# A change to a kernel

A Trainium2 kernel in raw Bass. Each change is traced through the code before it is run; then its result is given, and at the end why.

## The inputs

From the reference program:

~~~python
kernel_name = 'mk_decoder_postln_d2_seqx_r8_a964a9'
~~~

The reference program's inputs, by name, type and shape:

~~~text
x: float32 [16, 128, 128]
ctx_1024: float32 [16, 128, 128]
mask_Bx1xSxS2_if1: int32 [16, 1, 128, 128]
L0_attn_Wq: float32 [128, 128]
L0_attn_bq: float32 [128]
L0_attn_Wk: float32 [128, 128]
L0_attn_bk: float32 [128]
L0_attn_Wv: float32 [128, 128]
L0_attn_bv: float32 [128]
L0_attn_Wp: float32 [128, 128]
L0_attn_bp: float32 [128]
L0_attn_bias_table: float32 [249, 16]
L0_attn_temperature: float32 [1]
L0_xattn_Wq: float32 [128, 128]
L0_xattn_bq: float32 [128]
L0_xattn_Wk: float32 [128, 128]
L0_xattn_bk: float32 [128]
L0_xattn_Wv: float32 [128, 128]
L0_xattn_bv: float32 [128]
L0_xattn_We: float32 [128, 256]
L0_xattn_be: float32 [128]
L0_ffn_routers: float32 [4, 128, 16]
L0_ffn_W1: float32 [16, 128, 512]
L0_ffn_W2: float32 [16, 512, 128]
L1_attn_Wq: float32 [128, 128]
L1_attn_Wk: float32 [128, 128]
L1_attn_Wv: float32 [128, 128]
L1_attn_Wo: float32 [128, 128]
L1_xattn_Wq: float32 [128, 128]
L1_xattn_Wk: float32 [128, 128]
L1_xattn_Wv: float32 [128, 128]
L1_xattn_Wo: float32 [128, 128]
L1_xattn_bo: float32 [128]
L1_ffn_w1: float32 [512, 128]
L1_ffn_conv_w: float32 [512, 1, 3]
L1_ffn_conv_b: float32 [512]
L1_ffn_w2: float32 [128, 512]
~~~

## The kernel

This version passes the check below. Parts that the changes do not touch are left out, as marked.

~~~python
from contextlib import ExitStack
import concourse.bass as bass
from concourse import mybir
F32 = mybir.dt.float32
BF16 = mybir.dt.bfloat16
I32 = mybir.dt.int32
ALU = mybir.AluOpType
ACT = mybir.ActivationFunctionType
AX = mybir.AxisListType
P = 128
D = 128
NSEQ = 16
H = 16
HD = D // H
CB = 4
CT = CB * P
NCH = NSEQ // CB
NIT = NCH // 2
QUADS = H // 4
E = 16
FF = 512
FC = FF // P
# ... lines 23 to 25 left out
MAGIC = 1.5 * 2.0 ** 23
# ... lines 27 to 30 left out
def decoder(nc, a, out):
    ctx = ExitStack()
    with ctx:
        def sb(name, shape, dt=F32):
            return ctx.enter_context(nc.sbuf_tensor(name, shape, dt))
        def sem(name):
            return ctx.enter_context(nc.semaphore(name))
# ... lines 38 to 47 left out
        big = sb("big", [P, 16384])
# ... lines 49 to 52 left out
        scratch_e = sb("scratch_e", [P, 4096])
# ... lines 54 to 66 left out
        xc = [chunks[:, n, :].rearrange("p (b d) -> p b d", b=CB) for n in range(3)]
# ... lines 68 to 78 left out
        zt = [sb(f"zt{p}", [P, CB, D]) for p in range(2)]
        xo = [sb(f"xo{p}", [P, CB, D]) for p in range(2)]
# ... lines 81 to 84 left out
        f1t = sb("f1t", [P, FF], BF16)
        f2t = sb("f2t", [P, FC, D], BF16)
        ident = sb("ident", [P, P])
        ident_b = sb("ident_b", [P, P], BF16)
# ... lines 89 to 97 left out
        conv_w = sb("conv_w", [P, FC, 3])
        conv_b = sb("conv_b", [P, FC])
# ... lines 100 to 105 left out
        stats = sb("stats", [P, NSEQ, 6])
        lnv = sb("lnv", [P, 4, NSEQ])
        tab = sb("tab", [P, 2, H])
        small = sb("small", [P, 16, NSEQ])
        WT_X, WT_A1, WT_O1, WT_A2, WT_O2 = 0, 5, 8, 9, 12
        bank = [ctx.enter_context(nc.psum_tensor(f"bank{n}", [P, 1024], F32)) for n in range(4)]
        def pb(n):
            return bank[n // 2][:, 512 * (n % 2):512 * (n % 2) + 512]
# ... lines 114 to 158 left out
        b_ready = [sem(f"bank{b}_filled") for b in range(8)]
        b_free = [sem(f"bank{b}_read") for b in range(8)]
        g_x_loaded = sem2("g_x_loaded")
        g_c_loaded = sem2("g_c_loaded")
        g_ln_done = sem2("g_ln_done")
        g_x_stored = sem2("g_x_stored")
# ... lines 165 to 170 stand in the diff
        hq_made = sem("hq_made")
        moe_loaded = sem("moe_loaded")
        w1_loaded = sem("w1_loaded")
        w2_loaded = sem("w2_loaded")
        xturn_ready = sem("xturn_ready")
# ... lines 176 to 207 left out
        def looped(eng, link, body, count, steps):
            start = link.base + link.n
            with eng.Fori(0, count, 1) as i:
                link.base, link.n = start + i * steps, 0
                body(i)
# ... lines 213 to 220 stand in the diff
            return ap.rearrange("p (b d) -> p b d", b=4)
        def over(ap, n):
            return ap.unsqueeze(1).broadcast_to([P, n, ap.shape[1]])
        def along(ap, n):
            return ap.unsqueeze(2).broadcast_to([P, ap.shape[1], n])
        def weights_of(s):
            base = (0, WT_A1, WT_A2)[s]
            src = w0 if s == 0 else wt
            return [src[:, base + n, :] for n in range(4)]
        BUILD = (("q", "k", "v"), ("x", "q", "k", "v"), ("x", "q", "k", "v"))
        WHEN = {"x": (0, 1), "q": (1, 0), "k": (1, 1), "v": (2, 0)}
        def nbuild(s, c, what):
            return sum(NCH * len(BUILD[k]) for k in range(s)) + len(BUILD[s]) * c + BUILD[s].index(what)
        def build_at(s, t, half, build):
            c, m = t // CB + 1, t % CB
            for what in BUILD[s]:
                if c < NCH and WHEN[what] == (m, half):
                    build(s, c, what)
        def attn_sp(sp, s, src, dst):
            turned = (a["x_T"], None, a["ctx_T"])[s]
            def load(c):
                n, p = NCH * s + c, c % 2
                if c >= 3:
                    sp.wait_ge(z_made, CB * (n - 2))
                sp.dma_start(xc[c % 3], src[CT * c:CT * c + CT, :].rearrange("(b t) d -> t b d", b=CB)).then_inc(
                    x_loaded[p], 16)
                if s != 1:
                    if c >= 2:
                        sp.wait_ge(build_ready, nbuild(s, c - 2, "v") + 1)
                    sp.dma_start((xt if s == 0 else ct)[p], turned[:, CT * c:CT * c + CT]).then_inc(t_loaded[p], 16)
            def restack(c):
                n, p = NCH * s + c, c % 2
# ... lines 253 to 268 left out
            def store(c):
                n, p = NCH * s + c, c % 2
                sp.wait_ge(ln_done[p], n // 2 + 1)
                sp.dma_start(dst[CT * c:CT * c + CT, :].rearrange("(b t) d -> t b d", b=CB), xo[p][:, :, :]).then_inc(
# ... lines 273 to 284 left out
            for p in range(2):
                sp.wait_ge(x_stored[p], 16 * NIT * (s + 1))
        def build_pe(pe, s, c, what):
# ... lines 288 to 299 left out
            elif what == "k":
                if s == 2:
                    pe.wait_ge(t_loaded[p], 16 * (NIT + c // 2) + 16)
# ... lines 303 to 308 left out
        def build_act(act, s, c, what):
            n, p = NCH * s + c, c % 2
            if what == "x":
                act.wait_ge(build_ready, nbuild(s, c, what) + 1)
                act.copy(xt[p], pb(6)).then_inc(build_free, 1)
            elif what != "v":
# ... lines 315 to 318 left out
                act.activation(qkp[:, p, w, 0, :], pb(6), ACT.Identity, bias=abias[:, 2 * s + w:2 * s + w + 1]).then_inc(
                    part1_made, 1)
        def build_dve(dve, s, c, what):
# ... lines 322 to 334 left out
            elif what != "x":
# ... lines 336 to 339 left out
                dve.scalar_tensor_tensor(rest[p][w][:, :], pb(6), abias[:, 2 * s + w:2 * s + w + 1],
                                         qkp[:, p, w, 0, :], ALU.add, ALU.subtract).then_inc(build_free, 1)
        def attn_pool(pool, s):
            for c in range(NCH):
                n, p = NCH * s + c, c % 2
                for w in range(2):
# ... lines 346 to 350 left out
                    pool.tensor_tensor(qkp[:, p, w, 2, :], rest[p][w][:, :], qkp[:, p, w, 1, :],
                                       ALU.subtract).then_inc(parts_made[p], 1)
                if s != 1:
                    pool.wait_ge(x_loaded[p], 16 * (n // 2) + 16)
                    pool.tensor_tensor(xc[c % 3], xc[c % 3], over(row_bias[:, s, :], CB), ALU.add).then_inc(
                        bias_added, 1)
        def attn_pe(pe, s):
            wo = weights_of(s)[3]
            base = NSEQ * s
            def scores(g, half):
# ... lines 361 to 363 left out
                for b in range(2):
                    dst = bank[0][:, 512 * b:512 * b + 512]
# ... lines 366 to 380 left out
            def scores_t(g, half):
# ... lines 382 to 384 left out
                for b in range(2):
                    dst = bank[1][:, 512 * b:512 * b + 512]
# ... lines 387 to 405 left out
            for t in range(NSEQ + 4):
# ... lines 407 to 415 left out
                if 0 <= t - 4 < NSEQ:
# ... lines 417 to 421 left out
                    pe.transpose(pb(7)[:, 0:P], onorm[:, :], ident[:, :]).then_inc(oh_ready, 1)
# ... lines 423 to 426 left out
                if 0 <= t - 4 < NSEQ:
                    g = base + t - 4
                    pe.wait_ge(oh_made, g + 1)
                    pe.matmul(pb(7)[:, 0:D], oh[:, :], wo, start=True, stop=True).then_inc(proj_ready, 1)
# ... lines 431 to 439 left out
                if t < NSEQ:
# ... lines 441 to 445 left out
                    pe.transpose(pb(7).bitcast(BF16)[:, 0:P], nparts[:, :], ident_b[:, :]).then_inc(mt_ready, 1)
# ... lines 447 to 459 left out
        def attn_act(act, s):
            base = NSEQ * s
            def exp_of(g, half):
# ... lines 463 to 465 left out
                act.activation(probs[g % 2][:, 1024 * half:1024 * half + 1024], bank[1][:, :], ACT.Exp,
                               scale=score_scale[:, s:s + 1]).then_inc(exp_done, 1)
            for what in BUILD[s]:
                build_act(act, s, 0, what)
            for t in range(NSEQ + 4):
# ... lines 471 to 473 left out
                if 0 <= t - 4 < NSEQ:
# ... lines 475 to 478 left out
                    act.copy(oh[:, :], pb(7)[:, 0:P]).then_inc(oh_made, 1)
# ... lines 480 to 482 left out
                if 0 <= t - 2 < NSEQ:
# ... lines 484 to 487 left out
                    act.copy(osb[g % 2][:, :], pb(4)).then_inc(o_copied, 1)
# ... lines 489 to 514 left out
        def layernorm(dve, link, z, n, dst):
            ln_begin(dve, link, n)
            ln_newton(dve, link, n)
            return ln_scale(dve, link, z, n, dst)
        LN_STEPS = 10 + 9
        def attn_dve(dve, link, s):
# ... lines 521 to 527 left out
            for t in range(NSEQ + 4):
# ... lines 529 to 533 left out
                if t < NSEQ:
# ... lines 535 to 539 left out
                    dve.tensor_tensor(nparts[:, 2 * H:3 * H], nrest[:, :], nparts[:, H:2 * H],
                                      ALU.subtract).then_inc(nm_ready, 1)
                if 0 <= t - 4 < NSEQ:
                    g, c, j = base + t - 4, (t - 4) // CB, (t - 4) % CB
                    dve.wait_ge(proj_ready, g + 1)
                    if s != 1 and j == 0:
                        dve.wait_ge(bias_added, NCH * (1 if s == 2 else 0) + c + 1)
                    dve.tensor_tensor(zt[c % 2][:, j, :], pb(7)[:, 0:D], xc[c % 3][:, j, :], ALU.add).then_inc(
# ... lines 548 to 550 left out
                if 0 <= t - 3 < NSEQ:
# ... lines 552 to 557 left out
                    dve.tensor_tensor(onorm[:, :].rearrange("p (h d) -> p h d", h=H), ot[:, :, 0:HD],
                                      along(rden[:, :], HD), ALU.mult).then_inc(on_ready, 1)
                build_at(s, t, 1, lambda *b: build_dve(dve, *b))
                if t < NSEQ:
# ... lines 562 to 566 left out
                    dve.tensor_tensor(mexp, over(mt_sb[:, :], H), m48[:, :, :], ALU.mult).then_inc(mexp_ready, 1)
# ... lines 568 to 573 left out
        def scale_chunk(dve, link, s, c):
# ... lines 575 to 577 left out
            ln_scale(dve, link, zt[p], CB, xo[p]).then_inc(ln_done[p], 1)
# ... lines 579 to 584 left out
        def prep_sp(sp):
            def load(dst, src):
                sp.dma_start(dst, src).then_inc(front_loaded, 16)
# ... lines 588 to 610 left out
        def prep_act(act):
            late_n = [0]
            def late(dst, src):
                late_n[0] += 1
                act.dma_start(dst, src).then_inc(late_loaded, 16)
# ... lines 616 to 634 left out
        def prep_pool(pool):
# ... lines 636 to 649 left out
            diagonal(ident[:, :], [[-1, P]], 0, 1).then_inc(const_made, 1)
            pool.memset(ones[:, :], 1.0).then_inc(const_made, 1)
            diagonal(ident_b[:, :], [[-1, P]], 0, 1).then_inc(const_made, 1)
# ... lines 653 to 658 left out
            pool.memset(big[:, 0:8192], 0.0).then_inc(zeroed_pool, 1)
# ... lines 660 to 674 left out
        def prep_dve(dve, link):
            dve.memset(big[:, 8192:16384], 0.0).then_inc(zeroed_dve, 1)
# ... lines 677 to 686 left out
            link(dve.tensor_tensor(rowsr, rows32, rows_b[:, 0, :, :], ALU.subtract))
            dve.tensor_copy(rows_b[:, 1, :, :], rowsr).then_inc(rows_made, 1)
            dve.wait_ge(rows_made, 2)
            dve.tensor_tensor(rows_b[:, 2, :, :], rowsr, rows_b[:, 1, :, :], ALU.subtract).then_inc(rows_made, 1)
            dve.wait_ge(front_loaded, 16 * FRONT)
            link(dve.tensor_scalar(score_scale[:, 0:1], score_scale[:, 0:1], 0.1, 10.0, ALU.max, ALU.min))
            link(dve.tensor_scalar(score_scale[:, 0:1], score_scale[:, 0:1], float(D) ** 0.5, None, ALU.mult))
            link(dve.reciprocal(score_scale[:, 0:1], score_scale[:, 0:1]))
            dve.wait_ge(late_loaded, 16 * LATE)
            for n, f in enumerate((f1nat, f2nat)):
                dve.tensor_reduce(wsc[:, n:n + 1], f, AX.X, ALU.add, apply_absolute_value=True).then_inc(abs_made, 1)
            dve.wait_ge(abs_total, 1)
            link(dve.tensor_scalar(wsc[:, 2:4], pb(6)[:, 0:2], 1.0 / (D * FF), 1e-5, ALU.mult, ALU.max))
            link(dve.reciprocal(wsc[:, 4:6], wsc[:, 2:4]))
            for n, (f, t) in enumerate(((f1nat, f1t[:, :]), (f2nat, f2t[:, :, :].rearrange("p c d -> p (c d)")))):
                link(dve.tensor_scalar(f, f, wsc[:, 4 + n:5 + n], MAGIC, ALU.mult, ALU.add))
                link(dve.tensor_scalar(f, f, MAGIC, 1.0, ALU.subtract, ALU.min))
# ... lines 704 to 706 left out
        XSCALE = float(D) ** -0.5
        def xattn_sp(sp, src, dst):
            for i in range(NIT):
                for p in range(2):
                    c = 2 * i + p
                    if i:
                        sp.wait_ge(g_ln_done[p], i)
                    sp.dma_start(xc[p], src[CT * c:CT * c + CT, :].rearrange("(b t) d -> t b d", b=CB)).then_inc(
                        g_x_loaded[p], 16)
                    sp.dma_start(ct[p], a["ctx_T"][:, CT * c:CT * c + CT]).then_inc(g_c_loaded[p], 16)
                for p in range(2):
                    c = 2 * i + p
                    sp.wait_ge(g_ln_done[p], i + 1)
                    sp.dma_start(dst[CT * c:CT * c + CT, :].rearrange("(b t) d -> t b d", b=CB), xo[p][:, :, :]).then_inc(
                        g_x_stored[p], 16)
            for p in range(2):
                sp.wait_ge(g_x_stored[p], 16 * NIT)
# ... lines 724 to 765 stand in the diff
                                   start=True, stop=True, skip_group_check=True)
# ... lines 767 to 779 stand in the diff
                    ins = act.activation(p_tok[:, P * j:P * j + P], pb(7)[:, P * j:P * j + P], ACT.Exp,
                                         bias=small[:, 0, j:j + 1], scale=XSCALE, accum_out=small[:, 1, j:j + 1])
# ... lines 782 to 805 stand in the diff
                layernorm(dve, link, zt[p], CB, xo[p]).then_inc(g_ln_done[p], 1)
        XATTN_STEPS = 2 * (1 + 1 + CB - 1 + CB + LN_STEPS + CB - 1)
        xt_all = scratch_e[:, 0:2048]
        tmps = scratch_e[:, 2048:4096].rearrange("p (n m) -> p n m", n=8)
        shift_sb, exp_sb, cand_sb, cnt_sb, cum_sb, base_sb, rank_sb = (tmps[:, n, :] for n in range(7))
# ... lines 811 to 817 left out
        xsT_sb = [qkp32[:, 4 * FF + 2 * D + D * u:4 * FF + 2 * D + D * u + D] for u in range(2)]
# ... lines 819 to 827 left out
        def moe_sp(sp, src, dst):
            sp.dma_start(tok_x, src.rearrange("(b t) d -> t b d", b=NSEQ)).then_inc(moe_loaded, 16)
            sp.dma_start(w1_sb.rearrange("p (e f) -> p e f", e=E), a["L0_ffn_W1"].rearrange("e d f -> d e f")).then_inc(w1_loaded, 16)
            sp.dma_start(w2_sb.rearrange("p (e c d) -> p e c d", e=E, c=FC),
                         a["L0_ffn_W2"].rearrange("e (c p) d -> p e c d", p=P)).then_inc(w2_loaded, 16)
            def store(l, j0, j1):
                sp.wait_ge(y_made, NB * l + j1)
                sp.dma_start(slots_y[P * j0:P * j1, :].rearrange("(b p) d -> p b d", p=P),
                             ys_sb[:, D * j0:D * j1].rearrange("p (b d) -> p b d", d=D)).then_inc(y_stored, 16)
            for l in range(NL):
                sp.wait_ge(scattered, 16 * NSEQ * (l + 1))
                for g, (j0, j1) in enumerate(GROUPS):
                    if g >= 2:
                        sp.wait_ge(xsT_ready, NB * l + GRP * (g - 1))
                    sp.dma_start(xs_sb[g % 2][:, 0:D * (j1 - j0)].rearrange("p (b d) -> p b d", d=D),
# ... lines 843 to 849 left out
            sp.dma_start(dst.rearrange("(b t) d -> t b d", b=NSEQ), tok_x).then_inc(moe_stored, 16)
            sp.wait_ge(moe_stored, 16)
        def moe_pool(pool):
# ... lines 853 to 859 left out
            pool.tensor_scalar(iota_e64, iota_e, 64.0, None, ALU.add).then_inc(pool_step, 1)
# ... lines 861 to 863 left out
            pool.memset(small[:, SEG1, :], 1.0).then_inc(pool_step, 1)
# ... lines 865 to 896 left out
        def moe_pe(pe, l):
# ... lines 898 to 917 left out
            def turn_x(j, m, u, k):
                if k is not None:
                    pe.wait_ge(xs_loaded, 16 * (len(GROUPS) * l + k + 1))
                pe.wait_ge(xsT_made, NB * l + j - 1 if not isinstance(j, int) or j > 0 else NB * l)
                pe.transpose(pb(u)[:, 0:P], xs_sb[m // GRP][:, D * (m % GRP):D * (m % GRP) + D], ident[:, :]).then_inc(xsT_ready, 1)
            def hidden(j, u):
                e = offset(j)
                pe.wait_ge(xsT_made, NB * l + j + 1)
                pe.wait_ge(h_made, NB * l + j - 1 if not isinstance(j, int) or j > 0 else NB * l)
                pe.matmul(pb(2 + u), xsT_sb[u], w1_sb[:, bass.ds(e, FF)], start=True, stop=True).then_inc(h_ready, 1)
            def turn_h(j, u):
                pe.wait_ge(h_made, NB * l + j + 1)
                pe.wait_ge(hT_made, NB * l + j - 1 if not isinstance(j, int) or j > 0 else NB * l)
# ... lines 931 to 933 left out
            def out_rows(j, u):
                e = offset(j)
                pe.wait_ge(hT_made, NB * l + j + 1)
                pe.wait_ge(y_made, NB * l + j - 1 if not isinstance(j, int) or j > 0 else NB * l)
# ... lines 938 to 955 left out
        def moe_act(act, l):
            for g in (0, 2):
                act.wait_ge(xturn_ready, 4 * l + g + 1)
                act.copy(xt_all[:, 512 * g:512 * g + 512], pb(g)).then_inc(xturn_a, 1)
            act.wait_ge(shifted, l + 1)
            act.activation(exp_sb, shift_sb, ACT.Exp).then_inc(expd, 1)
            def step(j, m, k=None):
                u = m % 2
                known = isinstance(j, int)
                if not known or 0 <= j - 1 < NB:
                    act.wait_ge(h_ready, NB * l + j)
                    act.activation(h_sb[1 - u], pb(2 + 1 - u), ACT.Silu).then_inc(h_made, 1)
                if not known or 0 <= j - 3 < NB:
                    act.wait_ge(y_ready, NB * l + j - 2)
                    act.copy(ys_sb[:, bass.ds((j - 3) * D, D)], pb(6 + 1 - u)[:, 0:D]).then_inc(y_made, 1)
            block_steps(act, step)
        def moe_dve(dve, link, l):
# ... lines 973 to 979 left out
            dve.tensor_tensor(te(shift_sb), logits, along(sm[:, LMAX, :], E), ALU.subtract).then_inc(shifted, 1)
            dve.wait_ge(expd, l + 1)
            link(dve.tensor_reduce(sm[:, EMAX, :], te(exp_sb), AX.X, ALU.max))
            link(dve.tensor_reduce(sm[:, ESUM, :], te(exp_sb), AX.X, ALU.add))
            link(dve.reciprocal(sm[:, EREC, :], sm[:, ESUM, :]))
            link(dve.tensor_tensor(sm[:, WSEL, :], sm[:, EMAX, :], sm[:, EREC, :], ALU.mult))
            link(dve.tensor_tensor(te(cand_sb), te(exp_sb), along(sm[:, EMAX, :], E), ALU.is_equal))
            link(dve.scalar_tensor_tensor(cand_sb, cand_sb, -64.0, iota_e64, ALU.mult, ALU.add))
            link(dve.tensor_reduce(sm[:, IDX, :], te(cand_sb), AX.X, ALU.min))
# ... lines 989 to 991 left out
            link(dve.tensor_tensor_scan(cum_sb, seg, cnt_sb, 0.0, ALU.mult, ALU.add))
            link(dve.tensor_scalar(sm[:, NEXP, :], et(cum_sb)[:, :, NSEQ - 1], 1.0 / P,
                                   (P - 1) / P - 0.5 + 0.5 / P, ALU.mult, ALU.add))
            link(dve.tensor_scalar(sm[:, NEXP, :], sm[:, NEXP, :], MAGIC, None, ALU.add))
            link(dve.tensor_scalar(sm[:, BLK, :], sm[:, NEXP, :], MAGIC, None, ALU.subtract))
            link(dve.tensor_tensor_scan(sm[:, BEND, :], sm[:, SEG1, :], sm[:, BLK, :], 0.0, ALU.mult, ALU.add))
            link(dve.tensor_tensor(sm[:, BSTART, :], sm[:, BEND, :], sm[:, BLK, :], ALU.subtract))
            link(dve.tensor_tensor(base_sb, cum_sb, cnt_sb, ALU.subtract))
            link(dve.scalar_tensor_tensor(et(base_sb), along(sm[:, BSTART, :], NSEQ), float(P), et(base_sb),
                                          ALU.mult, ALU.add))
            link(dve.tensor_tensor(te(rank_sb), te(pb(5)[:, 0:NSEQ * E]), et(base_sb).rearrange("p e t -> p t e"),
                                   ALU.add))
            link(dve.tensor_tensor(rank_sb, rank_sb, onehot_b, ALU.mult))
            link(dve.tensor_reduce(sm[:, POS, :], te(rank_sb), AX.X, ALU.add))
            dve.tensor_copy(posi, sm[:, POS, :]).then_inc(pos_ready, 1)
            link(dve.tensor_tensor(te(cmp_sb[:, :]), over(sm[:, BEND, :], NB), along(blocks_f, E), ALU.is_le))
            link(dve.tensor_reduce(bexp, te(cmp_sb[:, :]), AX.X, ALU.add))
            link(dve.tensor_scalar(bexp, bexp, float(E - 1), float(FF), ALU.min, ALU.mult))
            dve.tensor_copy(boff, bexp).then_inc(block_ready, 1)
            def step(j, m, k=None):
                u = m % 2
                known = isinstance(j, int)
# ... lines 1014 to 1020 left out
            for g in range(4):
                dve.wait_ge(gathered[g], 16 * 4 * (l + 1))
                ins = dve.tensor_tensor(tok_x[:, 4 * g:4 * g + 4, :], tok_y[:, 4 * g:4 * g + 4, :],
                                        along(sm[:, WSEL, 4 * g:4 * g + 4], D), ALU.mult)
            ins.then_inc(tok_made, 1)
        MOE_STEPS = 8 + 12 + 3
        def moe_end_dve(dve, link):
            link(dve.tensor_tensor(tok_in, tok_in, tok_x, ALU.add))
            for t in range(NSEQ):
                link(dve.bn_stats(stats[:, t, :], tok_in[:, t, :]))
            layernorm(dve, link, tok_in, NSEQ, tok_x).then_inc(moe_ln, 1)
        hp = [scratch_b[:, 528 * c:528 * c + 520].rearrange("p (b t) -> p b t", b=CB) for c in range(FC)]
        xq_f = scratch_b[:, 2112:2624]
        diag = scratch_b[:, 2624:3136]
        inv_rows = scratch_b[:, 3136:3648]
# ... lines 1036 to 1169 stand in the diff
            attn_sp(sp, 0, x_stage[0], x_stage[1])
            xattn_sp(sp, x_stage[1], x_stage[2])
            moe_sp(sp, x_stage[2], x_stage[3])
            attn_sp(sp, 1, x_stage[3], x_stage[4])
            sp.dma_start(mask_int.rearrange("q (b k) -> q b k", b=NSEQ),
# ... lines 1175 to 1178 left out
        def _(pe):
# ... lines 1180 to 1184 left out
            with pe.Fori(0, NIT, 1) as i:
                xattn_pe(pe, i)
            pe.wait_ge(moe_loaded, 16)
            with pe.Fori(0, NL, 1) as l:
                moe_pe(pe, l)
# ... lines 1190 to 1197 stand in the diff
            act.wait_ge(prep_done, 2)
            act.wait_ge(rows_stored, 16 * 3)
            act.wait_ge(const_made, CONSTS)
            attn_act(act, 0)
            with act.Fori(0, NIT, 1) as i:
                xattn_act(act, i)
            with act.Fori(0, NL, 1) as l:
# ... lines 1205 to 1212 stand in the diff
            pool.wait_ge(front_loaded, 16 * FRONT)
            attn_pool(pool, 0)
            moe_pool(pool)
            pool.wait_ge(moe_ln, 1)
            pool.memset(big[:, 0:8192], 0.0).then_inc(zeroed_pool, 1)
# ... lines 1218 to 1220 left out
        def _(dve):
# ... lines 1222 to 1225 left out
            looped(dve, link, lambda i: xattn_dve(dve, link, i), NIT, XATTN_STEPS)
# ... lines 1227 to 1229 left out
            looped(dve, link, lambda l: moe_dve(dve, link, l), NL, MOE_STEPS)
            dve.wait_ge(tok_made, NL)
            moe_end_dve(dve, link)
            dve.memset(big[:, 8192:16384], 0.0).then_inc(zeroed_dve, 1)
            attn_dve(dve, link, 1)
            dve.wait_ge(mask_loaded, 16)
            dve.tensor_scalar(mask_neg.rearrange("p b k -> p (b k)"), mask_int, 0.0, NEG, ALU.is_equal,
                              ALU.mult).then_inc(mask_made, 1)
# ... lines 1238 to 1244 stand in the diff
        "L0_xattn_bq", "L0_xattn_bk", "L0_xattn_bv", "L0_xattn_be", "L0_ffn_routers", "L0_ffn_W1", "L0_ffn_W2",
        "L1_xattn_bo", "L1_ffn_conv_w", "L1_ffn_conv_b"]
_TURNED = {"x_T": "x", "ctx_T": "ctx_1024"}
for _name in ("L0_xattn_Wq", "L0_xattn_Wk", "L0_xattn_Wv", "L0_xattn_We", "L1_attn_Wq", "L1_attn_Wk", "L1_attn_Wv",
              "L1_attn_Wo", "L1_xattn_Wq", "L1_xattn_Wk", "L1_xattn_Wv", "L1_xattn_Wo", "L1_ffn_w1", "L1_ffn_w2"):
    _TURNED[_name + "_T"] = _name
def kernel(**inputs):
# ... lines 1252 to 1263 left out
    out = nc.dram_tensor("out_0", (NSEQ, P, D), F32, kind="ExternalOutput").ap()
# ... lines 1265 to 1267 left out
~~~

## The check

Each version is built for the chip and then run in the instruction-level simulator with its race detector on. The run must end, and the outputs must be finite and agree with the reference within bounds. A version can fail by a data race, a semaphore race, a deadlock, NaN or inf, wrong values, a read of memory that it has not written, or a refusal by the build. The simulator fills memory that was never written with NaN and refuses most reads of bytes that still belong to an earlier tile.

## Change 1, to the kernel above

~~~diff
--- before.py
+++ after.py
@@ -165,6 +165,7 @@
         nbias_ready = sem("nbias_ready")
         p_made = sem("p_made")
         xq_made = sem("xq_made")
+        tap_made = sem("tap_made")
         conv_made = sem("conv_made")
         silu_made = sem("silu_made")
         qscale_made = sem("qscale_made")
@@ -213,8 +214,8 @@
                 assert link.n == steps, (body, link.n, steps)
             link.base, link.n = start + count * steps, 0
         UB = [[2, 1, 1, 1, 1, 1, 1, 1], [1, 1, 2, 2, 2, 2, 4, 4]]
-        def ub(b, stage, i, p, k=0):
-            return (2 * NIT * UB[0][b] if stage else 0) + (2 * i + p) * UB[stage][b] + k
+        def ub(b, i, p, k=0):
+            return (2 * i + p) * UB[0][b] + k
         def heads(ap):
             return ap.rearrange("p (h q) -> p h q", q=P)
         def four(ap):
@@ -724,42 +725,42 @@
         def xattn_pe(pe, i):
             for p in range(2):
                 def fill(b, k=0):
-                    pe.wait_ge(b_free[b], ub(b, 0, i, p, k))
+                    pe.wait_ge(b_free[b], ub(b, i, p, k))
                 pe.wait_ge(g_x_loaded[p], 16 * i + 16)
                 fill(0)
                 for j in range(CB):
                     mm = pe.transpose(pb(0)[:, P * j:P * j + P], xc[p][:, j, :], ident[:, :])
                 mm.then_inc(b_ready[0], 1)
                 pe.wait_ge(g_c_loaded[p], 16 * i + 16)
-                pe.wait_ge(b_free[0], ub(0, 0, i, p) + 1)
+                pe.wait_ge(b_free[0], ub(0, i, p) + 1)
                 fill(2)
                 pe.matmul(pb(2), wt[:, WT_X, :], xt[p], start=True, stop=True).then_inc(b_ready[2], 1)
                 fill(3)
                 pe.matmul(pb(3), wt[:, WT_X + 1, :], ct[p], start=True, stop=True).then_inc(b_ready[3], 1)
                 fill(4)
                 pe.matmul(pb(4), wt[:, WT_X + 2, :], ct[p], start=True, stop=True).then_inc(b_ready[4], 1)
-                pe.wait_ge(b_free[2], ub(2, 0, i, p) + 1)
+                pe.wait_ge(b_free[2], ub(2, i, p) + 1)
                 fill(5)
                 pe.matmul(pb(5), wt[:, WT_X + 3, :], q_t, start=True, stop=False)
-                pe.wait_ge(b_free[3], ub(3, 0, i, p) + 1)
+                pe.wait_ge(b_free[3], ub(3, i, p) + 1)
                 pe.matmul(pb(5), wt[:, WT_X + 4, :], k_t, start=False, stop=True).then_inc(b_ready[5], 1)
-                pe.wait_ge(b_free[4], ub(4, 0, i, p) + 1)
+                pe.wait_ge(b_free[4], ub(4, i, p) + 1)
                 fill(6)
                 for j in range(CB):
                     mm = pe.transpose(pb(6)[:, P * j:P * j + P], v_t[:, P * j:P * j + P], ident[:, :])
                 mm.then_inc(b_ready[6], 1)
-                pe.wait_ge(b_free[5], ub(5, 0, i, p) + 1)
+                pe.wait_ge(b_free[5], ub(5, i, p) + 1)
                 fill(7)
                 for j in range(CB):
                     mm = pe.matmul(pb(7)[:, P * j:P * j + P], ent_t[:, P * j:P * j + P], v_t[:, P * j:P * j + P],
                                    start=True, stop=True, skip_group_check=True)
                 mm.then_inc(b_ready[7], 1)
-                pe.wait_ge(b_free[7], ub(7, 0, i, p) + 1)
+                pe.wait_ge(b_free[7], ub(7, i, p) + 1)
                 for j in range(CB):
                     mm = pe.transpose(pb(0)[:, P * j:P * j + P], p_tok[:, P * j:P * j + P], ident[:, :])
                 mm.then_inc(b_ready[0], 1)
-                pe.wait_ge(b_free[0], ub(0, 0, i, p, 1) + 1)
-                pe.wait_ge(b_free[6], ub(6, 0, i, p) + 1)
+                pe.wait_ge(b_free[0], ub(0, i, p, 1) + 1)
+                pe.wait_ge(b_free[6], ub(6, i, p) + 1)
                 fill(1)
                 for j in range(CB):
                     mm = pe.matmul(pb(1)[:, P * j:P * j + P], p_t[:, P * j:P * j + P], v_tok[:, P * j:P * j + P],
@@ -767,13 +768,13 @@
                 mm.then_inc(b_ready[1], 1)
         def xattn_act(act, i):
             for p in range(2):
-                act.wait_ge(b_ready[0], ub(0, 0, i, p) + 1)
+                act.wait_ge(b_ready[0], ub(0, i, p) + 1)
                 act.copy(xt[p], pb(0)).then_inc(b_free[0], 1)
-                act.wait_ge(b_ready[2], ub(2, 0, i, p) + 1)
+                act.wait_ge(b_ready[2], ub(2, i, p) + 1)
                 act.activation(q_t, pb(2), ACT.Identity, bias=xbias[:, 0:1]).then_inc(b_free[2], 1)
-                act.wait_ge(b_ready[4], ub(4, 0, i, p) + 1)
+                act.wait_ge(b_ready[4], ub(4, i, p) + 1)
                 act.activation(v_t, pb(4), ACT.Identity, bias=xbias[:, 2:3]).then_inc(b_free[4], 1)
-                act.wait_ge(b_ready[5], ub(5, 0, i, p) + 1)
+                act.wait_ge(b_ready[5], ub(5, i, p) + 1)
                 act.activation(ent_t, pb(5), ACT.Tanh, bias=xbias[:, 3:4]).then_inc(b_free[5], 1)
                 act.wait_ge(nbias_ready, 2 * i + p + 1)
                 for j in range(CB):
@@ -782,24 +783,24 @@
                 ins.then_inc(b_free[7], 1)
         def xattn_dve(dve, link, i):
             for p in range(2):
-                dve.wait_ge(b_ready[3], ub(3, 0, i, p) + 1)
+                dve.wait_ge(b_ready[3], ub(3, i, p) + 1)
                 dve.tensor_scalar(k_t, pb(3), xbias[:, 1:2], None, ALU.add).then_inc(b_free[3], 1)
-                dve.wait_ge(b_ready[6], ub(6, 0, i, p) + 1)
+                dve.wait_ge(b_ready[6], ub(6, i, p) + 1)
                 dve.tensor_copy(v_tok, pb(6)).then_inc(b_free[6], 1)
-                dve.wait_ge(b_ready[7], ub(7, 0, i, p) + 1)
+                dve.wait_ge(b_ready[7], ub(7, i, p) + 1)
                 link(dve.tensor_reduce(small[:, 0, 0:CB], four(pb(7)), AX.X, ALU.max, negate=True))
                 dve.tensor_scalar(small[:, 0, 0:CB], small[:, 0, 0:CB], XSCALE, None, ALU.mult).then_inc(nbias_ready, 1)
-                dve.wait_ge(b_ready[0], ub(0, 0, i, p, 1) + 1)
+                dve.wait_ge(b_ready[0], ub(0, i, p, 1) + 1)
                 dve.tensor_copy(p_t[:, :], pb(0)).then_inc(b_free[0], 1)
                 link(dve.reciprocal(small[:, 2, 0:CB], small[:, 1, 0:CB]))
-                dve.wait_ge(b_ready[1], ub(1, 0, i, p) + 1)
+                dve.wait_ge(b_ready[1], ub(1, i, p) + 1)
                 for j in range(CB):
                     ins = dve.scalar_tensor_tensor(zt[p][:, j, :], pb(1)[:, P * j:P * j + P], small[:, 2, j:j + 1],
                                                    xc[p][:, j, :], ALU.mult, ALU.add)
                     if j < CB - 1:
                         link(ins)
                 ins.then_inc(b_free[1], 1)
-                dve.wait_ge(b_free[1], ub(1, 0, i, p) + 1)
+                dve.wait_ge(b_free[1], ub(1, i, p) + 1)
                 for j in range(CB):
                     link(dve.bn_stats(stats[:, j, :], zt[p][:, j, :]))
                 dve.wait_ge(g_x_stored[p], 16 * i)
@@ -1036,134 +1037,164 @@
         hc = [scratch_b[:, 3648 + 512 * n:4160 + 512 * n] for n in range(2)]
         q_f = [scratch_b[:, 4672 + 512 * n:5184 + 512 * n] for n in range(2)]
         magic_t = scratch_b[:, 5700:5701]
-        hs = scratch_e[:, 0:2048].rearrange("p (c t) -> p c t", c=FC)
+        hs = [big[:, 2048 * n:2048 * n + 2048].rearrange("p (c t) -> p c t", c=FC) for n in range(2)]
         xq_b = scratch_e[:, 2048:2304].bitcast(BF16)
         xqT_b = scratch_e[:, 2304:2560].bitcast(BF16)
         hq_b = [scratch_e[:, 2560 + 256 * n:2816 + 256 * n].bitcast(BF16) for n in range(2)]
         hqT_b = [scratch_e[:, 3072 + 256 * n:3328 + 256 * n].bitcast(BF16) for n in range(2)]
+        def fb(b, n, k=0):
+            return NCH * UB[0][b] + n * UB[1][b] + k
         def ffn_sp(sp, src, dst):
-            for i in range(NIT):
-                for p in range(2):
-                    c = 2 * i + p
-                    if i:
-                        sp.wait_ge(g_ln_done[p], NIT + i)
-                    sp.dma_start(xc[p], src[CT * c:CT * c + CT, :].rearrange("(b t) d -> t b d", b=CB)).then_inc(
-                        g_x_loaded[p], 16)
-                for p in range(2):
-                    c = 2 * i + p
-                    sp.wait_ge(g_ln_done[p], NIT + i + 1)
-                    sp.dma_start(dst[CT * c:CT * c + CT, :].rearrange("(b t) d -> t b d", b=CB), xo[p][:, :, :]).then_inc(
-                        g_x_stored[p], 16)
+            def load(c):
+                if c >= 2:
+                    sp.wait_ge(xq_made, c - 1)
+                if c >= 3:
+                    sp.wait_ge(b_free[7], fb(7, c - 2))
+                sp.dma_start(xc[c % 3], src[CT * c:CT * c + CT, :].rearrange("(b t) d -> t b d", b=CB)).then_inc(
+                    g_x_loaded[c % 2], 16)
+            load(0)
+            load(1)
+            for c in range(NCH):
+                if c + 2 < NCH:
+                    load(c + 2)
+                sp.wait_ge(g_ln_done[c % 2], NIT + c // 2 + 1)
+                sp.dma_start(dst[CT * c:CT * c + CT, :].rearrange("(b t) d -> t b d", b=CB),
+                             xo[c % 2][:, :, :]).then_inc(g_x_stored[c % 2], 16)
             for p in range(2):
                 sp.wait_ge(g_x_stored[p], 16 * 2 * NIT)
-        def ffn_pe(pe, i):
-            for p in range(2):
-                n = 2 * i + p
-                def fill(b, k=0):
-                    pe.wait_ge(b_free[b], ub(b, 1, i, p, k))
+        def ffn_pe(pe):
+            def turn(k):
+                n, j = k // CB, k % CB
+                b = 4 + j % 2
+                pe.wait_ge(silu_made, FC * n + FC)
+                pe.wait_ge(b_free[b], fb(b, n, j // 2))
+                for c in range(FC):
+                    mm = pe.transpose(pb(b)[:, P * c:P * c + P], hs[n % 2][:, c, P * j:P * j + P], ident[:, :])
+                mm.then_inc(b_ready[b], 1)
+            def bring_down(k):
+                n, j = k // CB, k % CB
+                pe.wait_ge(hq_made, k + 1)
+                pe.wait_ge(b_free[6], fb(6, n, j))
+                for c in range(FC):
+                    mm = pe.transpose(pb(6).bitcast(BF16)[:, P * c:P * c + P], hq_b[j % 2][:, P * c:P * c + P],
+                                      ident_b[:, :])
+                mm.then_inc(b_ready[6], 1)
+                pe.wait_ge(b_free[6], fb(6, n, j) + 1)
+                pe.wait_ge(b_free[7], fb(7, n, j))
+                for c in range(FC):
+                    mm = pe.matmul(pb(7)[:, 0:D], hqT_b[j % 2][:, P * c:P * c + P], f2t[:, c, :], start=(c == 0),
+                                   stop=(c == FC - 1))
+                mm.then_inc(b_ready[7], 1)
+            def up_first(n):
                 pe.wait_ge(xq_made, n + 1)
-                fill(0)
+                pe.wait_ge(b_free[0], fb(0, n))
                 for j in range(CB):
                     mm = pe.transpose(pb(0).bitcast(BF16)[:, P * j:P * j + P], xq_b[:, P * j:P * j + P], ident_b[:, :])
                 mm.then_inc(b_ready[0], 1)
-                fill(1)
+                pe.wait_ge(b_free[1], fb(1, n))
                 pe.matmul(pb(1), ones[:, :], diag, start=True, stop=True).then_inc(b_ready[1], 1)
-                pe.wait_ge(b_free[0], ub(0, 1, i, p) + 1)
-                for c in range(FC):
-                    fill(2 + c % 2, c // 2)
-                    pe.matmul(pb(2 + c % 2), f1t[:, P * c:P * c + P], xqT_b, start=True, stop=True).then_inc(
-                        b_ready[2 + c % 2], 1)
-                def turn(j):
-                    fill(4 + j % 2, j // 2)
-                    for c in range(FC):
-                        mm = pe.transpose(pb(4 + j % 2)[:, P * c:P * c + P], hs[:, c, P * j:P * j + P], ident[:, :])
-                    mm.then_inc(b_ready[4 + j % 2], 1)
-                def down(j):
-                    pe.wait_ge(hq_made, CB * n + j + 1)
-                    fill(6, j)
-                    for c in range(FC):
-                        mm = pe.transpose(pb(6).bitcast(BF16)[:, P * c:P * c + P], hq_b[j % 2][:, P * c:P * c + P],
-                                          ident_b[:, :])
-                    mm.then_inc(b_ready[6], 1)
-                    pe.wait_ge(b_free[6], ub(6, 1, i, p, j) + 1)
-                    fill(7, j)
-                    for c in range(FC):
-                        mm = pe.matmul(pb(7)[:, 0:D], hqT_b[j % 2][:, P * c:P * c + P], f2t[:, c, :], start=(c == 0),
-                                       stop=(c == FC - 1))
-                    mm.then_inc(b_ready[7], 1)
-                pe.wait_ge(silu_made, FC * n + FC)
-                turn(0)
-                for j in range(CB):
-                    if j + 1 < CB:
-                        turn(j + 1)
-                    down(j)
-        def ffn_act(act, i):
-            for p in range(2):
-                n = 2 * i + p
-                act.wait_ge(b_ready[0], ub(0, 1, i, p) + 1)
-                act.copy(xqT_b, pb(0).bitcast(BF16)[:, 0:512]).then_inc(b_free[0], 1)
-                act.wait_ge(b_ready[1], ub(1, 1, i, p) + 1)
-                act.copy(inv_rows, pb(1)).then_inc(b_free[1], 1)
-                for c in range(FC):
+                pe.wait_ge(b_free[0], fb(0, n) + 1)
+            def up(n, c):
+                b = 2 + c % 2
+                pe.wait_ge(b_free[b], fb(b, n, c // 2))
+                pe.matmul(pb(b), f1t[:, P * c:P * c + P], xqT_b, start=True, stop=True).then_inc(b_ready[b], 1)
+            for k in range(-CB, NSEQ + 1):
+                n, c = (k + CB) // CB, (k + CB) % CB
+                if 0 <= k < NSEQ:
+                    turn(k)
+                if n < NCH and c == 0:
+                    up_first(n)
+                if n < NCH:
+                    up(n, c)
+                if 0 <= k - 1 < NSEQ:
+                    bring_down(k - 1)
+        def ffn_act(act):
+            def scaled(k):
+                b = 4 + k % 2
+                act.wait_ge(qscale_made, k + 1)
+                act.activation(q_f[k % 2], pb(b), ACT.Identity, bias=magic_t, scale=small[:, 4 + k % CB, 0:1]).then_inc(
+                    b_free[b], 1)
+            def turned(k):
+                act.wait_ge(b_ready[6], fb(6, 0, k) + 1)
+                act.copy(hqT_b[k % 2], pb(6).bitcast(BF16)[:, 0:512]).then_inc(b_free[6], 1)
+            for k in range(-CB, NSEQ + 1):
+                n, c = (k + CB) // CB, (k + CB) % CB
+                if n < NCH and c == 0:
+                    act.wait_ge(b_ready[0], fb(0, n) + 1)
+                    act.copy(xqT_b, pb(0).bitcast(BF16)[:, 0:512]).then_inc(b_free[0], 1)
+                    act.wait_ge(b_ready[1], fb(1, n) + 1)
+                    for b in (2, 3):
+                        act.wait_ge(b_free[b], fb(b, n))
+                    act.copy(inv_rows, pb(1)).then_inc(b_free[1], 1)
+                if 0 <= k < NSEQ:
+                    scaled(k)
+                if n < NCH:
+                    act.wait_ge(b_free[2 + c % 2], fb(2 + c % 2, n, c // 2) + 1)
+                    act.activation(four(hc[c % 2]), hp[c][:, :, 0:P], ACT.Identity, bias=conv_b[:, c:c + 1],
+                                   scale=conv_w[:, c, 0:1]).then_inc(tap_made, 1)
+                if 0 <= k - 1 < NSEQ:
+                    turned(k - 1)
+                if n < NCH:
                     act.wait_ge(conv_made, FC * n + c + 1)
-                    act.activation(hs[:, c, :], hc[c % 2], ACT.Silu).then_inc(silu_made, 1)
-                for j in range(CB):
-                    act.wait_ge(qscale_made, CB * n + j + 1)
-                    act.activation(q_f[j % 2], pb(4 + j % 2), ACT.Identity, bias=magic_t,
-                                   scale=small[:, 4 + j, 0:1]).then_inc(b_free[4 + j % 2], 1)
-                    act.wait_ge(b_ready[6], ub(6, 1, i, p, j) + 1)
-                    act.copy(hqT_b[j % 2], pb(6).bitcast(BF16)[:, 0:512]).then_inc(b_free[6], 1)
-        def ffn_dve(dve, link, i):
-            for p in range(2):
-                n = 2 * i + p
-                dve.wait_ge(g_x_loaded[p], 16 * (NIT + i + 1))
+                    act.activation(hs[n % 2][:, c, :], hc[c % 2], ACT.Silu).then_inc(silu_made, 1)
+        def ffn_dve(dve, link):
+            def quantise(n):
                 am, sc, inv = small[:, 0, 0:CB], small[:, 1, 0:CB], small[:, 2, 0:CB]
-                link(dve.tensor_reduce(am, xc[p], AX.X, ALU.max, apply_absolute_value=True))
+                x = xc[n % 3]
+                dve.wait_ge(g_x_loaded[n % 2], 16 * (NIT + n // 2 + 1))
+                link(dve.tensor_reduce(am, x, AX.X, ALU.max, apply_absolute_value=True))
                 link(dve.tensor_scalar(am, am, 1e-5, None, ALU.max))
                 link(dve.reciprocal(sc, am))
                 link(dve.tensor_scalar(sc, sc, 127.0, None, ALU.mult))
                 link(dve.tensor_scalar(inv, am, 1.0 / 127.0, wsc[:, 2:3], ALU.mult, ALU.mult))
                 for j in range(CB):
-                    link(dve.tensor_scalar(xq_f[:, P * j:P * j + P], xc[p][:, j, :], sc[:, j:j + 1], MAGIC, ALU.mult,
+                    link(dve.tensor_scalar(xq_f[:, P * j:P * j + P], x[:, j, :], sc[:, j:j + 1], MAGIC, ALU.mult,
                                            ALU.add))
+                dve.wait_ge(b_ready[1], fb(1, n))
                 for j in range(CB):
                     link(dve.tensor_scalar(diag[:, P * j:P * j + P], ident[:, :], inv[:, j:j + 1], None, ALU.mult))
                 dve.tensor_scalar(xq_b, xq_f, MAGIC, 127.0, ALU.subtract, ALU.min).then_inc(xq_made, 1)
-                dve.wait_ge(b_free[1], ub(1, 1, i, p) + 1)
-                for c in range(FC):
-                    b = 2 + c % 2
-                    dve.wait_ge(b_ready[b], ub(b, 1, i, p, c // 2) + 1)
-                    dve.tensor_tensor(hp[c][:, :, 1:P + 1], four(pb(b)), four(inv_rows), ALU.mult).then_inc(b_free[b], 1)
-                    dve.wait_ge(b_free[b], ub(b, 1, i, p, c // 2) + 1)
-                    dve.wait_ge(silu_made, max(FC * n + c - 1, 0) if isinstance(i, int) else FC * n + max(c - 1, 0))
-                    t = four(hc[c % 2])
-                    link(dve.tensor_scalar(t, hp[c][:, :, 0:P], conv_w[:, c, 0:1], conv_b[:, c:c + 1], ALU.mult, ALU.add))
-                    link(dve.scalar_tensor_tensor(t, hp[c][:, :, 1:P + 1], conv_w[:, c, 1:2], t, ALU.mult, ALU.add))
-                    dve.scalar_tensor_tensor(t, hp[c][:, :, 2:P + 2], conv_w[:, c, 2:3], t, ALU.mult, ALU.add).then_inc(
-                        conv_made, 1)
-                def out_row(j):
-                    dve.wait_ge(b_ready[7], ub(7, 1, i, p, j) + 1)
-                    dve.scalar_tensor_tensor(zt[p][:, j, :], pb(7)[:, 0:D], small[:, 4 + j, 1:2], xc[p][:, j, :],
-                                             ALU.mult, ALU.add).then_inc(b_free[7], 1)
-                    dve.wait_ge(b_free[7], ub(7, 1, i, p, j) + 1)
-                    link(dve.bn_stats(stats[:, j, :], zt[p][:, j, :]))
-                for j in range(CB):
-                    b = 4 + j % 2
-                    q = small[:, 4 + j, :]
-                    dve.wait_ge(b_ready[b], ub(b, 1, i, p, j // 2) + 1)
+            def residual(k):
+                n, j = k // CB, k % CB
+                dve.wait_ge(b_ready[7], fb(7, n, j) + 1)
+                dve.scalar_tensor_tensor(zt[n % 2][:, j, :], pb(7)[:, 0:D], small[:, 4 + j, 1:2], xc[n % 3][:, j, :],
+                                         ALU.mult, ALU.add).then_inc(b_free[7], 1)
+                dve.wait_ge(b_free[7], fb(7, n, j) + 1)
+                link(dve.bn_stats(stats[:, j, :], zt[n % 2][:, j, :]))
+                if j == CB - 1:
+                    dve.wait_ge(g_x_stored[n % 2], 16 * (NIT + n // 2))
+                    layernorm(dve, link, zt[n % 2], CB, xo[n % 2]).then_inc(g_ln_done[n % 2], 1)
+            quantise(0)
+            for k in range(-CB, NSEQ + 1):
+                n, c = (k + CB) // CB, (k + CB) % CB
+                if 0 <= k < NSEQ:
+                    b = 4 + k % 2
+                    q = small[:, 4 + k % CB, :]
+                    dve.wait_ge(b_ready[b], fb(b, k // CB, k % CB // 2) + 1)
                     link(dve.tensor_reduce(q[:, 2:3], pb(b), AX.X, ALU.max, apply_absolute_value=True))
                     link(dve.tensor_scalar(q[:, 2:3], q[:, 2:3], 1e-5, None, ALU.max))
                     link(dve.reciprocal(q[:, 3:4], q[:, 2:3]))
                     link(dve.tensor_scalar(q[:, 1:2], q[:, 2:3], 1.0 / 127.0, wsc[:, 3:4], ALU.mult, ALU.mult))
                     dve.tensor_scalar(q[:, 0:1], q[:, 3:4], 127.0, None, ALU.mult).then_inc(qscale_made, 1)
-                    if j:
-                        out_row(j - 1)
-                    dve.wait_ge(b_free[b], ub(b, 1, i, p, j // 2) + 1)
-                    dve.tensor_scalar(hq_b[j % 2], q_f[j % 2], MAGIC, 127.0, ALU.subtract, ALU.min).then_inc(hq_made, 1)
-                out_row(CB - 1)
-                dve.wait_ge(g_x_stored[p], 16 * (NIT + i))
-                layernorm(dve, link, zt[p], CB, xo[p]).then_inc(g_ln_done[p], 1)
-        FFN_STEPS = 2 * (5 + 2 * CB + 2 * FC + CB + 4 * CB + LN_STEPS + CB - 1)
+                if n < NCH:
+                    b = 2 + c % 2
+                    if c == 0:
+                        dve.wait_ge(b_free[1], fb(1, n) + 1)
+                    dve.wait_ge(b_ready[b], fb(b, n, c // 2) + 1)
+                    dve.tensor_tensor(hp[c][:, :, 1:P + 1], four(pb(b)), four(inv_rows), ALU.mult).then_inc(b_free[b], 1)
+                if 0 <= k < NSEQ:
+                    dve.wait_ge(b_free[4 + k % 2], fb(4 + k % 2, k // CB, k % CB // 2) + 1)
+                    dve.tensor_scalar(hq_b[k % 2], q_f[k % 2], MAGIC, 127.0, ALU.subtract, ALU.min).then_inc(hq_made, 1)
+                if n < NCH:
+                    t = four(hc[c % 2])
+                    dve.wait_ge(tap_made, FC * n + c + 1)
+                    link(dve.scalar_tensor_tensor(t, hp[c][:, :, 1:P + 1], conv_w[:, c, 1:2], t, ALU.mult, ALU.add))
+                    dve.scalar_tensor_tensor(t, hp[c][:, :, 2:P + 2], conv_w[:, c, 2:3], t, ALU.mult, ALU.add).then_inc(
+                        conv_made, 1)
+                if 0 <= k - 1 < NSEQ:
+                    residual(k - 1)
+                if c == CB - 2 and n + 1 < NCH:
+                    quantise(n + 1)
         @block.sync
         def _(sp):
             prep_sp(sp)
@@ -1190,8 +1221,7 @@
             attn_pe(pe, 1)
             pe.wait_ge(mask_made, 1)
             attn_pe(pe, 2)
-            with pe.Fori(0, NIT, 1) as i:
-                ffn_pe(pe, i)
+            ffn_pe(pe)
         @block.scalar
         def _(act):
             prep_act(act)
@@ -1205,8 +1235,7 @@
                 moe_act(act, l)
             attn_act(act, 1)
             attn_act(act, 2)
-            with act.Fori(0, NIT, 1) as i:
-                ffn_act(act, i)
+            ffn_act(act)
         @block.gpsimd
         def _(pool):
             prep_pool(pool)
@@ -1238,7 +1267,7 @@
             attn_dve(dve, link, 2)
             link(dve.memset(scratch_b[:, 0:2112], 0.0))
             link(dve.memset(magic_t, MAGIC))
-            looped(dve, link, lambda i: ffn_dve(dve, link, i), NIT, FFN_STEPS)
+            ffn_dve(dve, link)
 _INS = ["x", "mask_Bx1xSxS2_if1",
         "L0_attn_Wq", "L0_attn_bq", "L0_attn_Wk", "L0_attn_bk", "L0_attn_Wv", "L0_attn_bv", "L0_attn_Wp", "L0_attn_bp",
         "L0_attn_bias_table", "L0_attn_temperature",
~~~

### Trace

1. The diff in order.
 - `tap_made` is added. `ub` loses its stage argument.
 - `xattn_pe`, `xattn_act` and `xattn_dve` only change their `ub` calls.
 - `hs` moves from `scratch_e[:, 0:2048]` to two halves in `big[:, 0:4096]`, and `fb` is new.
 - `ffn_sp` loads chunks into `xc[c % 3]`, waiting on `xq_made` and `b_free[7]`.
 - `ffn_pe`, `ffn_act` and `ffn_dve` become one unrolled pipeline over k = -4..16, using banks 0 to 7, `hp`, `hc`, `q_f`, `hq_b`, `hqT_b`, `small`, `zt` and `xo`.
 - The first conv tap moves from DVE to ACT.
 - Three callers drop their loops.

2. Counts. The old stage 0 value was `(2*i+p)*UB[0][b]+k`, and the new `ub` gives the same. The old stage 1 base was `2*NIT*UB[0][b]` = 4*UB[0][b]. `fb` uses NCH = 4, so the base is equal. For bank 7 the base is 4, with 4 uses per chunk. For banks 2 to 5 the base is 4, with 2 uses per chunk. Bank 0 starts at 8. `fb(6, 0, k)` in ACT equals `fb(6, k//4, k%4)`, because UB[1][6] = 4. Every printed call of `ub` is converted.

3. Loads. Loads 0 and 1 follow the final `x_stored` waits of `attn_sp`. `load(2)` waits for `xq_made >= 1`, so load 0 has landed and been consumed before a second DMA counts on `g_x_loaded[0]`. `load(3)` targets xc[0]. It waits for `xq_made >= 2` and `b_free[7] >= fb(7,1)` = 8, which is all four residual reads of chunk 0. `quantise(0)` waits for 16*(2+0+1) = 48, and the cross-attention left 32. `quantise(2)` waits for 64. Both values agree, and no partial DMA count can satisfy either wait.

4. Stores. ln_done waits are 3, 3, 4, 4. Before writing xo, the layer norm of chunk 2 waits for `g_x_stored[0] >= 48`, which means store 0 has landed. SP issues store 0 before it blocks in `load(3)`. `quantise(3)` runs on DVE at k = 6, whereas chunk 0's norm ran at k = 4 and chunk 1's norm comes at k = 8. Does SP need chunk 1's norm before load 3? No: load(3) comes before that wait in iteration c = 1.

5. Progress in a middle step, k = 4 (n = 2, c = 0). PE turns 4 after `silu_made >= 8`, which ACT reached at k = 3. PE then runs `up_first(2)`, which needs `xq_made >= 3`, given by `quantise(2)` at k = 2. ACT copies banks 0 and 1; its `b_free[2] >= 8` and `b_free[3] >= 8` came from chunk 1. ACT then waits for qscale 5, which DVE makes from PE's turn. DVE writes hp after PE's up, and ACT then taps. PE's `bring_down(3)` waits for `hq_made >= 4` from k = 3, and for ACT's `turned(3)`, which follows the tap. DVE makes hq 5 after ACT's scaling, waits for `tap_made >= 9`, convolves, and runs `residual(3)`. ACT's silu follows the convolution. Every arrow goes to work already issued earlier in that step or in an earlier one, so no cycle appears.

6. Ends. At k = -4 there is no turn. DVE has already done `quantise(0)`, whose `b_ready[1] >= 4` was met in the cross-attention. At k = -2, `quantise(1)` waits for `b_ready[1] >= 5`, given by `up_first(0)`. At k = 12..15, n = 4, so only turn, scale and down work remain. At k = 16 only `bring_down(15)`, `turned(15)` and `residual(15)` run. The three engines use the same guards.

7. Reuse of the quantiser buffers. `diag` and `xq_b` are rewritten after `b_ready[1]` of the preceding chunk. The transposes of `xq_b` precede that matmul on PE, and the Trainium skill's TensorE page says matmuls start and complete in program order. `xqT_b` is rewritten after `b_ready[0]` of the next chunk, which is behind all four up matmuls. `inv_rows` is rewritten after both `b_free[2]` and `b_free[3]` show the preceding chunk's hp multiplies done. The order holds for each.

8. hp and hc. The removed waits were DVE's `b_free[b]` after the hp write and its `silu_made` before rewriting hc. ACT now waits for `b_free` before its tap, and DVE waits for `tap_made`, so DVE's own read of fresh hp is ordered through ACT. Could tap(2) overwrite hc[0] while silu(0) still reads it? Tap(1) follows silu(0) in ACT's strict FIFO; DVE waits for `tap_made` 2, raises `conv_made` 2, and ACT waits for that before tap(2). The chain closes. The next chunk's hp[c] write follows this chunk's tap read through `tap_made`.

9. Does ACT have legal operands and loaded weights? The tap uses Identity with [P,1] scale and bias in SBUF, a form `scaled` already used. The loads of `conv_w` and `conv_b` are in left-out lines. ACT reaches the tap through a DVE increment, and DVE was the earlier consumer, so its load waits carry over. The pad columns are zeroed under `link` before the first hp write.

10. hs. Chunk n+2 writes the half of chunk n at k = 4n+4 or later. `scaled(4n+3)` on ACT needed DVE's reduction of turn 4n+3, and thus PE's last read. The last earlier users of `big` belong to attention 2. The first silu follows PE's first up matmuls, and DVE's end of attention. The silu writes all 512 columns of each c before `turn` reads them, so no bytes in hs are unwritten. The exact alias names inside `big` are left out; no printed FFN buffer lies there.

11. Down path. q_f[k%2] is rewritten only after qscale k+3, which follows DVE's hq k. hq_b is rewritten at k+2, after `residual(k)` saw `b_ready[7]`. hqT_b is rewritten after `b_ready[6]` for k+2, behind matmul k. small[:, 4+j] is rewritten at k+4, after residual k at step k+1. Row 4 column 1 now stays live across `layernorm` at k = 4. The helper bodies are left out; the printed `lnv` and `stats` are the evident norm buffers, so no clash is shown. `quantise` rewrites rows 0 to 2 only after their linked readers.

12. PSUM. DVE reduces bank 4 or 5 before ACT reads it, through `qscale_made`. PE refills it only after ACT's `b_free`. Bank 6 is evacuated by ACT alone and bank 7 by DVE alone. PE refills 2 and 3 after DVE's multiply. No bank is met by two engines at once.

13. Forecast. Printed lines show no fault. The riskiest new access is ACT's tap write to `hc`, closed by the `tap_made` to `conv_made` chain. The residual risk is in unseen aliases of `big` and the hidden norm helpers. The version should pass.

Verdict before the run: it passes the check (chance of passing: 84 in 100).

### Result

The version passed the check.

## Why change 1 passed

A near version failed with a semaphore race:

~~~text
SemaphoreRace: DVE (I-11107) waits for semaphore $170 g_x_loaded0 >= 48, which can be met by SP (I-562) (incremented it to 48) and also by SP (I-564) (incremented it to 64): on hardware the wait may pass after either.
~~~

From that version to this one:

~~~diff
--- before.py
+++ after.py
@@ -1047,4 +1047,6 @@
         def ffn_sp(sp, src, dst):
             def load(c):
+                if c >= 2:
+                    sp.wait_ge(xq_made, c - 1)
                 if c >= 3:
                     sp.wait_ge(b_free[7], fb(7, c - 2))
~~~

The load path was easiest to break. `ffn_sp` issues `load(0)`, `load(1)` and then `load(2)` ahead of its first store, and `g_x_loaded[c % 2]` gives loads 0 and 2 the same semaphore. Cross-attention leaves that semaphore at 32. `quantise(0)` waits for 16*(2+0+1) = 48, load 0 takes it to 48 and load 2 to 64.

The line that holds is `sp.wait_ge(xq_made, c - 1)`. For c = 2 it waits for 1, and `quantise(0)` gives that only after its wait for 48 has passed and `xc[0]` has been read.

The near version lacks exactly this wait. Its message names the DVE wait on `g_x_loaded0 >= 48`, which SP (I-562), reaching 48, or SP (I-564), reaching 64, can meet. These are likely loads 0 and 2.

The rule comes from the message, and the Trainium skill's DMA page states it too: two DMAs in flight on one semaphore can fill the count before the first has landed.

Load 3 was covered even there. `b_free[7]` >= 8 needs chunk 0's four residuals, which come after `quantise(1)` on DVE.

The added wait makes no cycle. `xq_made` 1 needs no later load, and `load(3)` needs only `xq_made` 2, chunk 0's residuals and, because store 0 stands ahead of it on SP, chunk 0's layer norm, all issued on DVE by k = 4, before `quantise(3)` at k = 6.

The trace in hindsight. The forecast was right. Step 3 decided it: it found that `load(2)` waits for `xq_made` >= 1 before a second DMA counts on `g_x_loaded[0]`, which is the fault of the near version. The recounts hold: 48 and 64 for the loads, 8 for `b_free[7]`, 3, 3, 4, 4 for the layer norms. Step 9 inferred from left-out lines that the loads of `conv_w` and `conv_b` are complete before ACT's tap. Step 10 rested on unseen names inside `big`, and step 11 on the hidden norm helpers. The passing run settles these doubts for the simulator; on the chip they are not run.

To carry over. When a loop of loads is rewritten to prefetch further ahead, check for each semaphore shared by parity that the next DMA on it cannot be issued until the consumer's wait for the earlier DMA has passed or the increments which that wait counts have all been made, and that the wait added for this needs no later load.
